# Transformer layer: causal attention with low-rank keys, then top-2 mixture-of-experts

A Trainium2 kernel in raw Bass, and a series of changes to it. Each change is traced through the code, then its result is given.

The kernel runs 8 batches of 512 tokens through 64 attention steps, one step per batch and pair of heads. Every engine has its own program, and named semaphores order the engines. The Tensor engine writes scores, values and the output projection into PSUM, the Vector, Scalar and Pool engines do the softmax, copies and normalisations, and SP stores the residual `X`. Later stages of a batch (`post_*`) are threaded through the steps of the next batch, the last batch's through the slots that follow: they add attention into `X`, normalise, pick two experts per token and scatter the rows to DRAM by expert. Afterwards 71 slots of 128 rows, the first `BROAD` of them in two-slot tiles, go through the expert weights, and Pool adds the results into `out` by indirect DMA.

## The inputs

The reference program's inputs, by name, type and shape:

~~~text
L0_attn_x: float32 [8, 512, 128]
L0_attn_w_kv_down: float32 [128, 128]
L0_attn_w_kv_up: float32 [128, 2048]
L0_attn_w_q: float32 [128, 1024]
L0_attn_w_out: float32 [1024, 128]
L0_ffn_Wr: float32 [128, 8]
L0_ffn_Wg: float32 [8, 128, 512]
L0_ffn_Wu: float32 [8, 128, 512]
L0_ffn_Wd: float32 [8, 512, 128]
~~~

## The kernel

This version passes the check below. Parts that the changes do not touch are left out, as marked.

~~~python
from contextlib import ExitStack
import numpy as np
import concourse.bass as bass
from concourse import mybir
F32 = mybir.dt.float32
F32R = mybir.dt.float32r
BF16 = mybir.dt.bfloat16
I32 = mybir.dt.int32
U32 = mybir.dt.uint32
ALU = mybir.AluOpType
ACT = mybir.ActivationFunctionType
AX = mybir.AxisListType
P = 128
B, T, C = 8, 512, 128
NT = T // P
NH, HD = 16, 64
NP = NH // 2
R = 128
NTOK = B * T
TILES = NTOK // P
RING = 4
E, HID, K = 8, 512, 2
HC = HID // P
STEPS = B * NP
REGION = NTOK
XB = 4
FILLS = NP
ORDER = [1, 0, 2, 3]
POS = {i: k for k, i in enumerate(ORDER)}
ROW = C + 2
PAIR = 2 * P
SLOTS = (NTOK * K + E * (P - 1)) // P
COUNTED = B - 2
WIDE = 17
BROAD = 2 * WIDE
ALL = WIDE + SLOTS - BROAD
SPOTS = 2 * RING
assert COUNTED * T * K - E * (PAIR - 1) > (WIDE - 1) * PAIR
SCALE = HD ** -0.5
DEPTH_SCALE = 12 ** -0.5
EPS = 1e-5
MASKED = -1e30
BIG = 3e38
RANK_COL, TOTAL_COL = 64, 128
FAR = 2 * NTOK
def seen(eng, sem, count):
    if not isinstance(count, int) or count > 0:
        eng.wait_ge(sem, count)
def first_slot(t):
    return 2 * t if t < WIDE else t + WIDE
def tile_of(j):
    return j // 2 if j < BROAD else j - WIDE
def slots_of(t):
    return range(first_slot(t), first_slot(t + 1))
def landings(j):
    return 16 * (j // RING + 1) if j >= 0 else 0
def layer(nc, x, w_down, w_up, w_q, w_out, Wr, Wg, Wu, Wd, out):
    ctx = ExitStack()
    with ctx:
        def sb(name, shape, dt=F32):
            return ctx.enter_context(nc.sbuf_tensor(name, shape, dt))
        def sem(name):
            return ctx.enter_context(nc.semaphore(name))
        rows_dram = nc.dram_tensor("routed_rows", [E * REGION + P, ROW], F32).ap()
        X = sb("X", [P, TILES, C])
        XT = sb("XT", [P, 2, NTOK], F32R)
# ... lines 67 to 71 left out
        PT = sb("PT", [P, 2, NT, NT, P])
# ... lines 73 to 85 left out
        stats = sb("stats", [P, NT, 6])
        mv = sb("mv", [P, NT, 2])
        rstd = sb("rstd", [P, NT])
        power = sb("power", [P, NT])
        eps = sb("eps", [P, NT])
        base_e = sb("base_e", [P, NT])
        outT = sb("outT", [P, T])
        Wr_sb = sb("Wr_sb", [P, E])
        routed = sb("routed", [P, K, NT, ROW])
        idle_bf = sb("idle_bf", [P, T], BF16)
        before_bf = sb("before_bf", [P, P], BF16)
        ones_bf = sb("ones_bf", [P, P], BF16)
        const_i = sb("const_i", [P, P], I32)
# ... lines 99 to 124 left out
        pad_row = sb("pad_row", [P, RING])
        gate_v = sb("gate_v", [P, 1], I32)
        gate_p = sb("gate_p", [P, SPOTS + 1])
        meta_w = sb("meta_w", [P, SPOTS])
        meta_row = sb("meta_row", [P, SPOTS], I32)
        xn_sb = [PT[:, 0, j, i, :] for j, i in ((1, 0), (2, 0), (2, 1), (3, 0))]
        xn2T = outT
        up_hi = Wb[:, :, :]
        up_lo = XT[:, :, :].rearrange("p a n -> p (a n)").rearrange("p (e n) -> p e n", e=E)
        X_flat = X[:, :, :].rearrange("p a n -> p (a n)")
        x_in_tile = [X_flat[:, q * 2 * ROW:(q + 1) * 2 * ROW].rearrange("p (a r) -> p a r", a=2) for q in range(RING)]
        past, jumps = (X_flat[0:1, o:o + SLOTS * (E - 1)].rearrange("p (j e) -> p j e", e=E - 1) for o in (3 * T, 4 * T))
        xT_tile = [xT_sb[:, q, :, :] for q in range(2)]
# ... lines 138 to 150 left out
        low_ps = ctx.enter_context(nc.psum_tensor("low_ps", [P, 2 * T], F32))
        mid_ps = ctx.enter_context(nc.psum_tensor("mid_ps", [P, 2 * T], F32))
        top_ps = ctx.enter_context(nc.psum_tensor("top_ps", [P, 2 * T], F32))
        out_ps = ctx.enter_context(nc.psum_tensor("out_ps", [P, T], F32))
        post_ps = ctx.enter_context(nc.psum_tensor("post_ps", [P, T], F32))
# ... lines 156 to 158 left out
        eo_ps = [low_ps[:, 0:2 * C], out_ps[:, 0:2 * C]]
        def post_bank(b):
            return post_ps[:, :] if b < B - 1 else y_ps
        ROUTING = 21
        SCATTERS = {7: (0, 3), 8: (3, 6), 1: (6, 8)}
        SPLIT_HI = {STEPS - 22: [1], STEPS - 14: [5], STEPS - 3: [0], STEPS - 2: [4, 2], STEPS - 1: [6]}
        SPLIT_LO = {STEPS - 20: [1], STEPS - 12: [5], STEPS - 2: [0]}
        PLAIN, DIRECT = 2, 4
        SPLIT_ORDER = [1, 5, 0, 4, 2, 6, 3, 7]
# ... lines 168 to 185 left out
        def xT_ps(b):
            return post_ps[:, :] if b else low_ps[:, 0:T]
# ... lines 188 to 191 left out
        S = {n: sem(n) for n in (
            "stats_a", "aggr_a", "rstd_a", "xn_done", "xT_ready", "xThi_done", "xTlo_done",
            "idle_set", "wdT_ready", "wdT_copied", "kv_ready", "whi_done", "wlo_done",
            "qk_ready", "qkhi_done", "qklo_done", "v_ready", "v_copied", "s_ready", "max_done", "exp_done", "inv_done", "norm_done",
            "t0_ready", "t1_ready", "t2_ready", "t3_ready", "t0_copied", "t1_copied", "t2_copied", "t3_copied",
            "y_ready", "y_copied", "out_ready",
            "outT_copied", "outT_ready", "x2_done", "stats2", "rstd2", "xn2_done", "xn2T_ready", "xn2T_copied", "rows_copied",
            "logits_ready", "routing", "chosen_done", "gap_done", "gap_exp_done", "ranks_ready", "rows_done", "rows_written", "rows_late", "dest_done", "base_set", "gated",
            "wr_in", "zero_tile", "ffn_up_in", "ffn_down_in", "table_done", "tabling", "split_hi", "split_lo",
            "x_tile_in0", "x_tile_in1", "x_tile_in2", "x_tile_in3", "x_tile_T", "w_plain", "x_plain", "x_hi", "x_lo", "unit_hi", "unit_lo", "unit_copied", "meta_done", "g_ready", "u_ready", "silu_done", "h_done",
            "hT_ready", "hT_copied", "eo_ready", "down_ready", "eo_done", "eo_out0", "eo_out1", "eo_out2", "eo_out3", "x_out", "x_late")}
        block = ctx.enter_context(nc.Block())
        @block.sync
        def _(sp):
# ... lines 206 to 220 left out
            load_x(1)
            sp.dma_start(Wo_sb[:, :, :], w_out.rearrange("(g d) c -> d g c", d=P)).then_inc(wo_in, 16)
            for b in range(2, B):
                load_x(b)
# ... lines 225 to 232 left out
            def store_x(b):
                sp.wait_ge(S["x2_done"], b + 1)
                sp.dma_start(out[b * T:(b + 1) * T, :].rearrange("(t p) c -> p t c", p=P),
                             X[:, b * NT:(b + 1) * NT, :]).then_inc(S["x_out"] if b < COUNTED else S["x_late"], 16)
# ... lines 237 to 260 left out
        def _(pool):
# ... lines 262 to 307 left out
            def post_xn2(b):
                seen(pool, S["rstd2"], 2 * b + 2)
                seen(pool, S["rows_written"], 16 * (K * NT * min(b, COUNTED) + FILLS + 1))
                seen(pool, S["rows_late"], 16 * K * NT * (b - COUNTED))
                for t in range(NT):
                    nc.gpsimd.tensor_scalar(routed[:, 0, t, 0:C], X[:, NT * b + t, :],
                                            mv[:, t, 0:1], rstd[:, t:t + 1], ALU.subtract, ALU.mult).then_inc(S["xn2_done"], 1)
# ... lines 315 to 319 left out
            def post_rstd(b):
                seen(pool, S["stats2"], 8 * b + 8)
                nc.gpsimd.tensor_tensor(rstd[:, 0:NT], mv[:, 0:NT, 1], eps[:, :], ALU.add).then_inc(S["rstd2"], 1)
                seen(pool, S["rstd2"], 2 * b + 1)
                nc.gpsimd.tensor_tensor(rstd[:, 0:NT], rstd[:, 0:NT], power[:, 0:NT], ALU.pow).then_inc(S["rstd2"], 1)
            def post_scatter(b, first, end):
                if first == 0:
                    seen(pool, S["rows_done"], b + 1)
                    nc.gpsimd.tensor_tensor(gate_p[:, SPOTS:SPOTS + 1], eps[:, 0:1], eps[:, 0:1], ALU.add)
                for k, t in [(k, t) for k in range(K) for t in range(NT)][first:end]:
                    nc.gpsimd.indirect_dma_start(
                        out=rows_dram, out_offset=bass.IndirectOffsetOnAxis(ap=row_i[:, k, t:t + 1], axis=0),
                        in_=routed[:, k, t, :], in_offset=None).then_inc(S["rows_written"] if b < COUNTED else S["rows_late"], 16)
# ... lines 333 to 342 left out
            def fill(k):
                n = E * REGION // P // 8 // FILLS
                nc.gpsimd.dma_start(
                    rows_dram[0:E * REGION, :].rearrange("(k p a r) c -> k p a (r c)", k=FILLS, p=P, a=n)[k, :, :, :],
                    W_dn[:, :, :, :].rearrange("p e h c -> p (e h c)")[:, 0:8 * ROW].unsqueeze(1).to_broadcast([P, n, 8 * ROW])
                    ).then_inc(S["rows_written"], 16)
            def step(n, k, pre=None, post=None, fills=False):
                for i in ORDER:
                    norm(n, i)
                if pre is not None and k == 2:
                    pre_rstd(pre)
                    pre_norm(pre)
                if post is not None and k == 3:
                    post_rstd(post)
                    post_xn2(post)
                if fills and k < FILLS:
                    fill(k)
                if post is not None and k in SCATTERS:
                    scatter_at(post, k)
# ... lines 362 to 375 left out
            def scatter_slot(j, landing=None):
# ... lines 377 to 384 left out
                    .then_inc(S["gated"], 1)
                nc.gpsimd.indirect_dma_start(
                    out=out, out_offset=bass.IndirectOffsetOnAxis(ap=meta_row[:, spot:spot + 1], axis=0),
                    in_=eo_sb[spot], in_offset=None, bounds_check=NTOK + RING * P - 1, oob_is_err=True,
                    compute_op=ALU.add).then_inc(S[f"eo_out{q}"], 16)
            def late(j):
                if j == 0:
                    post_rstd(B - 1)
                    post_xn2(B - 1)
                if j == 7:
                    post_gap(B - 1)
                if 12 <= j < 12 + K * NT:
                    post_scatter(B - 1, j - 12, j - 11)
            pool.wait_ge(S["table_done"], 1)
            pool.wait_ge(S["x_out"], 16 * COUNTED)
            for j in range(BROAD):
                scatter_slot(j, landing_of(j) if j >= RING else None)
                late(j)
            pool.wait_ge(S["table_done"], 2)
            pool.wait_ge(S["x_late"], 16 * (B - COUNTED))
            for j in range(BROAD, SLOTS):
                scatter_slot(j, landing_of(j))
        @block.scalar
        def _(act):
            act.wait_ge(S["wdT_ready"], 1)
            nc.scalar.activation(wdT[:, :], post_ps[:, 0:P], ACT.Copy).then_inc(S["wdT_copied"], 1)
            def w_hi(W, half, ps=None):
                if ps is None:
                    act.wait_ge(w_in[f"q{half}"], 16)
                    ps = w_q_sb[:, half * T:(half + 1) * T]
                nc.scalar.activation(W[0][:, half * T:(half + 1) * T], ps, ACT.Copy).then_inc(S["whi_done"], 1)
            def pre_hi(b):
                seen(act, S["xT_ready"], b + 1)
                nc.scalar.activation(XT[:, 0, b * T:(b + 1) * T], xT_ps(b), ACT.Copy).then_inc(S["xThi_done"], 1)
            w_hi(Wq, 0)
            act.wait_ge(S["kv_ready"], 1)
            w_hi(Wk, 0, top_ps[:, 0:T])
            pre_hi(0)
            def qk_hi(n):
                for a in range(2):
                    seen(act, S["qk_ready"], 2 * n + a + 1)
                    nc.scalar.activation(qk_sb[:, 0, a, :], mid_ps[:, a * T:(a + 1) * T], ACT.Copy).then_inc(S["qkhi_done"], 1)
            def y_copy(n):
                seen(act, S["y_ready"], n + 1)
                nc.scalar.activation(y_sb[:, :], y_ps, ACT.Copy).then_inc(S["y_copied"], 1)
            def exps(n, i):
                for h in range(2):
                    seen(act, S["max_done"], 8 * n + 2 * POS[i] + h + 1)
                    nc.scalar.activation(p_at(i, h), p_at(i, h), ACT.Exp, bias=neg_max[:, i, h:h + 1], scale=-1.0,
                                         accum_out=row_sum[:, i, h:h + 1]).then_inc(S["exp_done"], 1)
            def t3_copy(n):
                seen(act, S["t3_ready"], n + 1)
                nc.scalar.activation(pt_sb(3), pt_ps(3), ACT.Copy).then_inc(S["t3_copied"], 1)
            def v_copy(n, half, t, bank=0):
                seen(act, S["v_ready"], n + 1)
                nc.scalar.activation(v_sb[:, half, t, :], mid_ps[:, bank * T:(bank + 1) * T], ACT.Copy).then_inc(S["v_copied"], 1)
            def step(n, k, cur=True, nxt=True, pre=None, post=None, v=True):
                if cur:
                    exps(n, 1)
                    exps(n, 0)
                if post is not None and k == 1:
                    post_out(post)
                if cur:
                    exps(n, 2)
                    exps(n, 3)
                y_copy(n - 1)
                if nxt:
                    qk_hi(n + 1)
                if pre is not None and k == 3:
                    pre_hi(pre)
                if post is not None and k == 4:
                    post_xn2T(post)
                if post is not None and k == 5:
                    post_gap(post)
                if n == STEPS - 1:
                    plain_xT()
                for e in SPLIT_HI.get(n, []):
                    split_hi(e)
                if n == STEPS - 3:
                    plain_weights()
                if v:
                    v_copy(n + 3, (k + 3) % NP // NT, (k + 3) % NT)
                if cur:
                    t3_copy(n)
            def split_hi(e):
                act.wait_ge(S["ffn_up_in"], 32 * E)
                if e in (0, 4):
                    act.wait_ge(S["v_ready"], B * NP)
                if e in (2, 3, 6, 7):
                    act.wait_ge(S["qk_ready"], 2 * STEPS)
                nc.scalar.activation(up_hi[:, e, :], W_ffn[:, e, :], ACT.Copy).then_inc(S["split_hi"], 1)
            def post_out(b):
                seen(act, S["out_ready"], NP * (b + 1))
                nc.scalar.activation(outT[:, :], out_ps[:, :], ACT.Copy).then_inc(S["outT_copied"], 1)
            def post_xn2T(b):
                seen(act, S["xn2T_ready"], b + 1)
                nc.scalar.activation(xn2T[:, :], post_bank(b), ACT.Copy).then_inc(S["xn2T_copied"], 1)
                seen(act, S["xn2_done"], 4 * b + 4)
                nc.scalar.activation(routed[:, 1, :, 0:C], routed[:, 0, :, 0:C], ACT.Copy).then_inc(S["rows_copied"], 1)
            def post_gap(b):
                seen(act, S["gap_done"], b + 1)
                nc.scalar.activation(gap_exp[:, :], gap[:, :], ACT.Exp).then_inc(S["gap_exp_done"], 1)
# ... lines 487 to 508 left out
            def plain_weights():
                act.wait_ge(S["table_done"], 1)
                e = nc.scalar.value_load(table[0:1, 0, 0:1], min_val=0, max_val=E - 1)
                nc.scalar.activation(w_plain, W_ffn[:, bass.ds(e, 1), :].rearrange("p e n -> p (e n)"), ACT.Copy).then_inc(S["w_plain"], 1)
            def plain_xT():
                seen(act, S["x_tile_T"], 1)
                nc.scalar.activation(xT_plain, post_ps[:, 0:PAIR], ACT.Copy).then_inc(S["x_plain"], 1)
            def unit_hi(j):
                e = nc.scalar.value_load(table[0:1, 0, bass.ds(first_slot(tile_of(j)), 1)], min_val=0, max_val=E - 1)
                seen(act, S["s_ready"], NT * STEPS)
                nc.scalar.activation(half_up[j % 2][:, 0, :, :], ffn_halves[:, bass.ds(e, 1), j % 2, :, :].rearrange("p e b n -> p (e b) n"),
                                     ACT.Copy).then_inc(S["unit_hi"], 1)
            def unit_copy(j):
                e = nc.scalar.snap(nc.scalar.value_load(table[0:1, 0, bass.ds(first_slot(tile_of(j)), 1)], min_val=0, max_val=E - 1))
                if j == DIRECT:
                    act.wait_ge(S["split_lo"], E)
                seen(act, S["g_ready"], j - 1)
                seen(act, S["u_ready"], j - 1)
                for part in range(2):
                    nc.scalar.activation(half_up[j % 2][:, part, :, :], up_halves[part][:, bass.ds(e, 1), j % 2, :, :].rearrange("p e b n -> p (e b) n"),
                                         ACT.Copy).then_inc(S["unit_copied"], 1)
            def tile_xT(t):
                n = P * len(slots_of(t))
                seen(act, S["x_tile_T"], t + 1)
                seen(act, S["u_ready"], first_slot(t - 1) if t > 2 else 0)
                nc.scalar.activation(xT_tile[t % 2][:, 0, 0:n], post_ps[:, 0:n], ACT.Copy).then_inc(S["x_hi"], 1)
            def tile_silu(j):
                seen(act, S["g_ready"], j + 1)
                seen(act, S["h_done"], j - 1)
                nc.scalar.activation(silu_sb[j % 2], g_ps[j % 2], ACT.Silu).then_inc(S["silu_done"], 1)
            def tile_hT(j):
                i = j - BROAD
                seen(act, S["hT_ready"], i + 1)
                seen(act, S["eo_ready"], i - 1)
                nc.scalar.activation(hT_sb[i % 2][:, :], out_ps[:, :], ACT.Copy).then_inc(S["hT_copied"], 1)
            def turn(j):
                t = tile_of(j)
# ... lines 546 to 551 left out
                if j > BROAD:
                    tile_hT(j - 1)
                if j < SLOTS:
                    tile_silu(j)
            def late(j):
                if j == 0:
                    post_out(B - 1)
                    split_hi(7)
                if j == 5:
                    post_xn2T(B - 1)
            for k in range(1, NP):
                step(NP * (B - 1) + k, k, nxt=k < NP - 1, post=B - 2, v=k < 5)
            split_hi(3)
            nc.scalar.activation(gap_exp[:, 0:1], eps[:, 0:1], ACT.Silu)
            y_copy(STEPS - 1)
# ... lines 567 to 570 left out
        def _(dve):
            nc.vector.memset(idle_bf[:, :], 0.0).then_inc(S["idle_set"], 1)
            dve.wait_ge(consts, 5)
            def pre_stats(b):
                dve.wait_ge(x_in[b], 16)
                for t in range(NT):
                    nc.vector.bn_stats(stats_a[:, t, :], X[:, NT * b + t, :])\
                        .then_inc(S["stats_a"], 1)
                seen(dve, S["stats_a"], NT * b + NT)
                for t in range(NT):
                    nc.vector.bn_aggr(mv_a[:, t, :], stats_a[:, t, :]).then_inc(S["aggr_a"], 1)
# ... lines 582 to 592 left out
            def w_lo(W, half, count, ps):
                dve.wait_ge(S["whi_done"], count)
                o = slice(half * T, (half + 1) * T)
                nc.vector.tensor_tensor(W[1][:, o], ps, W[0][:, o].bitcast(F32), ALU.subtract).then_inc(S["wlo_done"], 1)
# ... lines 597 to 607 left out
            def inv(n, i):
                seen(dve, S["exp_done"], 8 * n + 2 * POS[i] + 2)
                nc.vector.reciprocal(row_inv[:, i, :], row_sum[:, i, :]).then_inc(S["inv_done"], 1)
# ... lines 611 to 618 left out
            def step(n, k, cur=True, nxt=True, pre=None, post=None):
                if cur:
                    maxes(n, 1)
                    maxes(n, 0)
                    maxes(n, 2)
                    inv(n, 1)
                    maxes(n, 3)
                    inv(n, 0)
                    inv(n, 2)
                for e in SPLIT_LO.get(n, []):
                    split_lo(e)
                if pre is not None and k == 1:
                    pre_stats(pre)
                if n == 2:
                    w_lo(Wq, 1, 6, w_q_sb[:, T:2 * T])
                if post is not None and k == 2:
                    post_x2(post)
                if post is not None and k == 3:
                    post_aggr(post)
                if cur:
                    table_early(n)
                if post is not None and k == 5:
                    post_choose(post)
                if post is not None and k == 7:
                    post_weights(post)
                if cur:
                    inv(n, 3)
                    t_copy(n, 1)
                if nxt:
                    qk_lo(n + 1)
                if cur:
                    t_copy(n, 2)
                    t_copy(n, 0)
                if n == 1:
                    w_lo(Wk, 1, 5, post_ps[:, :])
                if post is not None and k == 2:
                    post_stats(post)
                if pre is not None and k == 3:
                    pre_lo(pre)
                if post is not None and k == 5:
                    post_chosen(post)
                if post is not None and k == 6:
                    post_rows(post)
            tabled = [0]
            def tab(ins):
                tabled[0] += 1
                ins.then_inc(S["tabling"], 1)
                dve.wait_ge(S["tabling"], tabled[0])
            def running_sum(of):
                for k, (a, b) in enumerate(((of, ends[:, 0, :]), (ends[:, 0, :], ends[:, 1, :]), (ends[:, 1, :], ends[:, 0, :]))):
# ... lines 669 to 691 left out
            def order_slots(first, end):
# ... lines 693 to 697 left out
                nc.vector.tensor_copy(table[:, :, first:end], table_f[:, :, first:end]).then_inc(S["table_done"], 1)
            def table_early(n):
                if n == STEPS - 8:
                    dve.wait_ge(S["x_out"], 16 * COUNTED)
# ... lines 702 to 710 left out
                if n == STEPS - 4:
                    tab(nc.vector.tensor_scalar(done[:, 0, 1:1 + E], ends[:, 0, 4:4 + E], float(BROAD), None, ALU.min))
                    tab(nc.vector.tensor_tensor(done[:, 1, 0:E], done[:, 0, 1:1 + E], done[:, 0, 0:E], ALU.subtract))
                    order_slots(0, BROAD)
            def table_late(k):
                first, end = BROAD, SLOTS
                if k == 0:
                    count_rows()
                    count_tiles(tiles_of[:, 1, 4:4 + E])
                if k == 1:
                    tab(nc.vector.tensor_tensor(tiles_of[:, 2, 4:4 + E], tiles_of[:, 1, 4:4 + E], done[:, 1, 0:E], ALU.subtract))
                    running_sum(tiles_of[:, 2, :])
                if k == 2:
                    tab(nc.vector.tensor_tensor(jump[:, 0:E - 1], done[:, 1, 1:E], tiles_of[:, 1, 4:3 + E], ALU.subtract))
                    tab(nc.vector.tensor_scalar(jump[:, 0:E - 1], jump[:, 0:E - 1], float(P), float(REGION), ALU.mult, ALU.add))
                    pass_experts(first, end)
                if k == 3:
                    place_slots(first, end)
                if k == 4:
                    tab(nc.vector.tensor_scalar(jump[:, E - 1:E], done[:, 1, 0:1], float(P), None, ALU.mult))
                    tab(nc.vector.tensor_scalar(table_f[:, 1, first:end], table_f[:, 1, first:end], jump[:, E - 1:E], float(E * REGION),
                                                ALU.add, ALU.min))
                if k == 5:
                    order_slots(first, end)
            def split_lo(e):
                dve.wait_ge(S["split_hi"], SPLIT_ORDER.index(e) + 1)
                nc.vector.tensor_tensor(up_lo[:, e, :], W_ffn[:, e, :], up_hi[:, e, :].bitcast(F32), ALU.subtract)\
                    .then_inc(S["split_lo"], 1)
            def post_x2(b):
                seen(dve, S["outT_ready"], b + 1)
                xs = X[:, 4 * b:4 * b + 4, :].rearrange("p a c -> p (a c)")
                nc.vector.tensor_tensor(xs, post_bank(b), xs, ALU.add).then_inc(S["x2_done"], 1)
            def post_stats(b):
                seen(dve, S["x2_done"], b + 1)
                for t in range(NT):
                    nc.vector.bn_stats(stats[:, t, :], X[:, 4 * b + t, :])\
                        .then_inc(S["stats2"], 1)
            def post_aggr(b):
                seen(dve, S["stats2"], 8 * b + 4)
                for t in range(NT):
                    nc.vector.bn_aggr(mv[:, t, :], stats[:, t, :]).then_inc(S["stats2"], 1)
            def made(b, k):
                seen(dve, S["routing"], ROUTING * b + k)
            def sig(ins):
                ins.then_inc(S["routing"], 1)
            def post_choose(b):
                seen(dve, S["logits_ready"], b + 1)
                ps = post_bank(b)
                sig(nc.vector.tensor_copy(logit[:, :, :].rearrange("p t e -> p (t e)"), ps[:, 0:NT * E]))
                for t in range(NT):
                    sig(nc.vector.max(top[:, t, :], ps[:, t * E:(t + 1) * E]))
                made(b, 5)
                nc.vector.tensor_tensor(gap[:, :], top[:, :, 1], top[:, :, 0], ALU.subtract).then_inc(S["gap_done"], 1)
                for t in range(NT):
                    sig(nc.vector.max_index(top_i[:, t, :], top[:, t, :], logit[:, t, :]))
            def post_chosen(b):
                made(b, 9)
                sig(nc.vector.tensor_copy(top_f[:, :, :], top_i[:, :, 0:K]))
                made(b, 10)
                for k in range(K):
                    sig(nc.vector.tensor_tensor(chosen[:, k, :, :], expert_id[:, :, :],
                                                top_f[:, :, k].unsqueeze(2).to_broadcast([P, NT, E]), ALU.is_equal))
                made(b, 12)
                nc.vector.tensor_tensor(chosen_bf[:, :, :], chosen[:, 0, :, :], chosen[:, 1, :, :], ALU.add)\
                    .then_inc(S["chosen_done"], 1)
            def post_rows(b):
                seen(dve, S["ranks_ready"], b + 1)
                ps = post_bank(b)
                sig(nc.vector.tensor_tensor(pos[:, :, :], ps[:, RANK_COL:RANK_COL + NT * E].rearrange("p (t e) -> p t e", e=E),
                                            base[:, :].unsqueeze(1).to_broadcast([P, NT, E]), ALU.add))
                made(b, 13)
                sig(nc.vector.tensor_tensor(base[:, :], ps[:, TOTAL_COL:TOTAL_COL + E], base[:, :], ALU.add))
                for k in range(K):
                    sig(nc.vector.tensor_tensor(picked[:, k, :, :], chosen[:, k, :, :], pos[:, :, :], ALU.mult))
                made(b, 16)
                sig(nc.vector.tensor_reduce(row_f[:, :, :], picked[:, :, :, :], AX.X, ALU.add))
# ... lines 787 to 833 left out
            def tile_meta(t):
                first, n = first_slot(t), len(slots_of(t))
                spot, q = first % SPOTS, first % RING
                seen(dve, S[f"x_tile_in{t % RING}"], landings(t))
                for j in slots_of(t):
                    seen(dve, S["gated"], j - SPOTS + 1)
                    seen(dve, S[f"eo_out{j % RING}"], landings(j - SPOTS))
                nc.vector.tensor_copy(meta_w[:, spot:spot + n], x_in_tile[t % RING][:, 0:n, C]).then_inc(S["meta_done"], 1)
                nc.vector.scalar_tensor_tensor(meta_row[:, spot:spot + n], x_in_tile[t % RING][:, 0:n, C + 1], float(FAR), pad_row[:, q:q + n],
                                               ALU.add, ALU.min).then_inc(S["meta_done"], 1)
            def tile_h(j):
                seen(dve, S["silu_done"], j + 1)
# ... lines 846 to 869 left out
                    if t:
                        tile_eo(t - 1)
                if j < SLOTS and j == slots_of(t)[-1]:
                    tile_meta(t)
            def late(j):
                if j == 0:
                    split_lo(3)
                if j == 1:
                    post_x2(B - 1)
                if j == 2:
                    split_lo(7)
                    post_stats(B - 1)
                    post_aggr(B - 1)
                if j == 7:
                    post_choose(B - 1)
                if j == 8:
                    post_chosen(B - 1)
                if j == 10:
                    post_rows(B - 1)
                if j == 11:
                    post_weights(B - 1)
                if 12 <= j < 18:
                    table_late(j - 12)
            for k in range(1, NP):
                step(NP * (B - 1) + k, k, nxt=k < NP - 1, post=B - 2)
            for e in (4, 2, 6):
                split_lo(e)
            for j in range(SLOTS + 1):
                turn(j)
                late(j)
        @block.tensor
        def _(pe):
# ... lines 902 to 907 left out
            pe.wait_ge(w_in["down"], 16)
            nc.tensor.transpose(post_ps[:, 0:P], w_down_sb, ident[:, :]).then_inc(S["wdT_ready"], 1)
            idle(out_ps, 3)
            pe.wait_ge(S["wdT_copied"], 1)
            def fold(name, ps, o):
                pe.wait_ge(w_in[name], 16)
                nc.tensor.matmul(ps, wdT[:, :], w_up_sb[:, o:o + T], start=True, stop=True).then_inc(S["kv_ready"], 1)
            def passes(dst, ws, vs, start, stop, **kw):
                nc.tensor.matmul(dst, ws[0], vs[0], start=start, stop=False, **kw)
                nc.tensor.matmul(dst, ws[1], vs[0], start=False, stop=False, **kw)
                return nc.tensor.matmul(dst, ws[0], vs[1], start=False, stop=stop, **kw)
            def pre_T(b, x2=0):
                seen(pe, S["xn_done"], NT * b + NT)
                seen(pe, S["x2_done"], x2)
                for t in range(NT):
                    last = nc.tensor.transpose(xT_ps(b)[:, t * P:(t + 1) * P], xn_sb[t], ident[:, :])
                last.then_inc(S["xT_ready"], 1)
            def project(n, pair, b):
                if n == 0:
                    pe.wait_ge(S["xTlo_done"], 1)
# ... lines 928 to 930 left out
                for a, W in enumerate((Wq, Wk)):
                    last = passes(mid_ps[:, a * T:(a + 1) * T], [w[:, pair * P:(pair + 1) * P] for w in W],
                                  [XT[:, part, b * T:(b + 1) * T] for part in range(2)], True, True)
                    last.then_inc(S["qk_ready"], 1)
            def v_chunk(n, b, half, t, bank=0):
                if half == 0 and t == 0:
                    seen(pe, S["xTlo_done"], b + 1)
                passes(mid_ps[:, bank * T:(bank + 1) * T], [XT[:, a, b * T + t * P:b * T + (t + 1) * P] for a in range(2)],
                       [w[:, half * T:(half + 1) * T] for w in Wv], True, True).then_inc(S["v_ready"], 1)
            def scores(n, i):
                if i == 1:
# ... lines 942 to 948 left out
                for k, (a, b) in enumerate(((0, 0), (0, 1), (1, 0))):
                    for h in range(2):
                        d = slice(h * HD, (h + 1) * HD)
                        last = nc.tensor.matmul(scores_at(i, h), qk_sb[d, a, 0, i * P:(i + 1) * P], qk_sb[d, b, 1, 0:P * (i + 1)],
                                                start=(k == 0), stop=(k == 2))
                last.then_inc(S["s_ready"], 1)
            def transposes(n, i):
                seen(pe, S["norm_done"], NT * n + POS[i] + 1)
                if i == 2:
                    seen(pe, S["t1_copied"], n + 1)
                if i == 0:
                    seen(pe, S["qklo_done"], 2 * min(n + 2, STEPS))
                    seen(pe, S["v_copied"], NT if n == 0 else 0)
                for h in range(2):
                    for j in range(i + 1):
                        last = nc.tensor.transpose(pt_ps(i)[:, h, j, :], p_at(i, h)[:, j * P:(j + 1) * P], ident[:, :])
                last.then_inc(S[f"t{i}_ready"], 1)
            def values(n, pair, cur):
                if cur:
                    seen(pe, S["max_done"], 8 * (n + 1) + 2)
# ... lines 969 to 971 left out
                for j in range(NT):
                    for h in range(2):
                        last = nc.tensor.matmul(y_ps[h * HD:(h + 1) * HD, j * P:T], v_sb[:, half, j, o + h * HD:o + (h + 1) * HD],
                                                PT[:, h, j, j:NT, :].rearrange("p i q -> p (i q)"), start=(j == 0), stop=(j == NT - 1))
                last.then_inc(S["y_ready"], 1)
            def project_out(n, pair):
                seen(pe, S["y_copied"], n + 1)
                nc.tensor.matmul(out_ps[:, :], Wo_sb[:, pair, :], y_sb[:, :], start=(pair == 0), stop=(pair == NP - 1),
                                 skip_group_check=True).then_inc(S["out_ready"], 1)
            def step(m, k, cur=True, nxt=True, pre=None, post=None, v=True):
                n = NP * m + k
                if cur:
                    for i in ORDER:
                        scores(n, i)
                values(n - 1, (k - 1) % NP, cur)
                if nxt:
                    project(n + 1, (k + 1) % NP, m + (k + 1) // NP)
                if cur:
                    transposes(n, 1)
                if post is not None:
                    if k == 1:
                        post_out(post)
                    if k == 4:
                        post_xn2T(post, pre)
                    if k == 6:
                        post_ranks(post)
                if pre is not None and k == 3:
                    pre_T(pre, m)
                project_out(n - 1, (k - 1) % NP)
                if n == STEPS - 1:
                    pe.wait_ge(S["table_done"], 1)
                    seen(pe, S["routing"], ROUTING * (B - 2) + 14)
                    tile_xT(0)
                if cur:
                    transposes(n, 2)
                if v:
                    seen(pe, S["qklo_done"], 2 * n + 3)
                    v_chunk(n + 3, m + (k + 3) // NP, (k + 3) % NP // NT, (k + 3) % NT)
                if cur:
                    transposes(n, 0)
                if post is not None and k == 4:
                    post_logits(post)
                if cur:
                    transposes(n, 3)
            def post_out(b):
                seen(pe, S["outT_copied"], b + 1)
                seen(pe, S["routing"], ROUTING * (b - 1) + 14)
                for t in range(NT):
                    last = nc.tensor.transpose(post_bank(b)[:, t * P:(t + 1) * P], outT[:, t * P:(t + 1) * P], ident[:, :])
                last.then_inc(S["outT_ready"], 1)
            def post_xn2T(b, pre=None):
                seen(pe, S["xn2_done"], 4 * b + 4)
                seen(pe, S["x2_done"], b + 1)
                if pre is not None:
                    seen(pe, S["xTlo_done"], pre + 1)
                for t in range(NT):
                    last = nc.tensor.transpose(post_bank(b)[:, t * P:(t + 1) * P], routed[:, 0, t, 0:C], ident[:, :])
                last.then_inc(S["xn2T_ready"], 1)
            def post_logits(b):
                pe.wait_ge(S["wr_in"], 16)
                seen(pe, S["xn2T_copied"], b + 1)
                for t in range(NT):
                    last = nc.tensor.matmul(post_bank(b)[:, t * E:(t + 1) * E], xn2T[:, t * P:(t + 1) * P], Wr_sb[:, :],
                                            start=True, stop=True)
                last.then_inc(S["logits_ready"], 1)
            def post_ranks(b):
                seen(pe, S["chosen_done"], b + 1)
                ranks = post_bank(b)[:, RANK_COL:RANK_COL + NT * E].rearrange("p (t e) -> p t e", e=E)
                total = post_bank(b)[:, TOTAL_COL:TOTAL_COL + E]
                kw = dict(skip_group_check=True)
                nc.tensor.matmul(ranks, before_bf[:, :], chosen_bf[:, :, :], start=True, stop=True, **kw)
                for t in range(NT - 1):
                    nc.tensor.matmul(ranks[:, t + 1:NT, :], ones_bf[:, :],
                                     chosen_bf[:, t:t + 1, :].to_broadcast([P, NT - 1 - t, E]), start=False, stop=True, **kw)
                for t in range(NT):
                    last = nc.tensor.matmul(total, ones_bf[:, :], chosen_bf[:, t, :], start=False, stop=True, **kw)
                last.then_inc(S["ranks_ready"], 1)
            fold("k0", top_ps[:, 0:T], 0)
            idle(out_ps, 6)
# ... lines 1051 to 1074 left out
                step(0, k, pre=1)
            for m in range(1, B - 1):
                for k in range(1, NP + 1):
                    step(m, k, pre=m + 1, post=m - 1)
            def tile_xT(t):
                seen(pe, S[f"x_tile_in{t % RING}"], landings(t))
                seen(pe, S["x_plain"], min(t, 1))
                seen(pe, S["x_lo"], t - 1)
                for r in range(len(slots_of(t))):
                    last = nc.tensor.transpose(post_ps[:, r * P:(r + 1) * P], x_in_tile[t % RING][:, r, 0:C], ident[:, :])
                last.then_inc(S["x_tile_T"], 1)
            def tile_up(j, dst, part):
                t = tile_of(j)
# ... lines 1088 to 1110 left out
            def tile_g(j):
                weights_in(j)
                seen(pe, S["x_lo"], tile_of(j))
                seen(pe, S["h_done"], j - 1)
                tile_up(j, g_ps[j % 2], 0).then_inc(S["g_ready"], 1)
            def tile_u(j):
                tile_up(j, u_ps[j % 2], 1).then_inc(S["u_ready"], 1)
            def tile_hT(j):
                i = j - BROAD
# ... lines 1120 to 1123 left out
                for k in range(HC):
                    last = nc.tensor.transpose(out_ps[:, k * P:(k + 1) * P], h_sb[j % 2][:, k * P:(k + 1) * P], ident[:, :])
                last.then_inc(S["hT_ready"], 1)
            def wide_down(j, e):
                t, half = tile_of(j), j % 2
                seen(pe, S["h_done"], j + 1)
                if half == 0:
                    seen(pe, S["eo_done"], 2 * (t - 1))
                for c in range(2):
                    for r in range(2):
                        last = nc.tensor.matmul(eo_ps[t % 2][:, r * C:(r + 1) * C], h_sb[half][:, c * PAIR + r * P:c * PAIR + (r + 1) * P],
                                                W_dn[:, bass.ds(e, 1), 2 * half + c, :].rearrange("p a c -> p (a c)"),
                                                start=(half + c + r == 0), stop=(half + c == 2), skip_group_check=True)
                last.then_inc(S["down_ready"], 1)
            def tile_down(j, e):
                i = j - BROAD
                seen(pe, S["hT_copied"], i + 1)
                seen(pe, S["eo_done"], j)
                for k in range(HC):
                    last = nc.tensor.matmul(eo_ps[0][:, 0:C], hT_sb[i % 2][:, k * P:(k + 1) * P],
                                            W_dn[:, bass.ds(e, 1), k, :].rearrange("p a c -> p (a c)"),
                                            start=(k == 0), stop=(k == HC - 1))
                last.then_inc(S["eo_ready"], 1)
            expert_reg = [nc.tensor.alloc_register(f"expert{q}") for q in range(RING)]
            def load_expert(t):
# ... lines 1149 to 1160 left out
                    tile_u(j)
                if ahead:
                    load_expert(t + 1)
                if j:
                    (wide_down if j <= BROAD else tile_down)(j - 1, expert(j - 1))
            def late(j):
                if j == 1:
                    post_out(B - 1)
                if j == 5:
                    post_xn2T(B - 1)
                if j == 6:
                    post_logits(B - 1)
                if j == 9:
                    post_ranks(B - 1)
                if j == BROAD - 2:
                    pe.wait_ge(S["table_done"], 2)
            for k in range(1, NP):
                step(B - 1, k, nxt=k < NP - 1, post=B - 2, v=k < 5)
            load_expert(0)
# ... lines 1180 to 1188 left out
_INS = {"L0_attn_x": (NTOK, C), "L0_attn_w_kv_down": None, "L0_attn_w_kv_up": None, "L0_attn_w_q": None,
        "L0_attn_w_out": None, "L0_ffn_Wr": None, "L0_ffn_Wg": None, "L0_ffn_Wu": None, "L0_ffn_Wd": None}
def kernel(**inputs):
# ... lines 1192 to 1195 left out
    for name, shape in _INS.items():
# ... lines 1197 to 1199 left out
        args.append(nc.dram_tensor(f"in_{name}", a.shape, mybir.dt.from_np(a.dtype), kind="ExternalInput").ap())
    args.append(nc.dram_tensor("out_0", (NTOK + RING * P, C), F32, kind="ExternalOutput").ap())
# ... lines 1202 to 1205 left out
~~~

## The check

Each version is built for the chip and then run in the instruction-level simulator with its race detector on. The run must end, and the outputs must be finite and agree with the reference within bounds. A version can fail by a data race (a PSUM bank conflict among them), a semaphore race, a deadlock, NaN or inf, wrong values, a read of memory that it has not written, or a refusal by the build. The simulator fills memory that was never written with NaN and refuses most reads of bytes that still belong to an earlier tile.

## Change 1, to the kernel above

~~~diff
--- before.py
+++ after.py
@@ -89,7 +89,7 @@
         power = sb("power", [P, NT])
         eps = sb("eps", [P, NT])
         base_e = sb("base_e", [P, NT])
-        outT = sb("outT", [P, T])
+        xn2T = sb("xn2T", [P, T])
         Wr_sb = sb("Wr_sb", [P, E])
         routed = sb("routed", [P, K, NT, ROW])
         idle_bf = sb("idle_bf", [P, T], BF16)
@@ -128,7 +128,6 @@
         meta_w = sb("meta_w", [P, SPOTS])
         meta_row = sb("meta_row", [P, SPOTS], I32)
         xn_sb = [PT[:, 0, j, i, :] for j, i in ((1, 0), (2, 0), (2, 1), (3, 0))]
-        xn2T = outT
         up_hi = Wb[:, :, :]
         up_lo = XT[:, :, :].rearrange("p a n -> p (a n)").rearrange("p (e n) -> p e n", e=E)
         X_flat = X[:, :, :].rearrange("p a n -> p (a n)")
@@ -442,8 +441,6 @@
                 if cur:
                     exps(n, 1)
                     exps(n, 0)
-                if post is not None and k == 1:
-                    post_out(post)
                 if cur:
                     exps(n, 2)
                     exps(n, 3)
@@ -473,9 +470,6 @@
                 if e in (2, 3, 6, 7):
                     act.wait_ge(S["qk_ready"], 2 * STEPS)
                 nc.scalar.activation(up_hi[:, e, :], W_ffn[:, e, :], ACT.Copy).then_inc(S["split_hi"], 1)
-            def post_out(b):
-                seen(act, S["out_ready"], NP * (b + 1))
-                nc.scalar.activation(outT[:, :], out_ps[:, :], ACT.Copy).then_inc(S["outT_copied"], 1)
             def post_xn2T(b):
                 seen(act, S["xn2T_ready"], b + 1)
                 nc.scalar.activation(xn2T[:, :], post_bank(b), ACT.Copy).then_inc(S["xn2T_copied"], 1)
@@ -555,9 +549,8 @@
                     tile_silu(j)
             def late(j):
                 if j == 0:
-                    post_out(B - 1)
                     split_hi(7)
-                if j == 5:
+                if j == 4:
                     post_xn2T(B - 1)
             for k in range(1, NP):
                 step(NP * (B - 1) + k, k, nxt=k < NP - 1, post=B - 2, v=k < 5)
@@ -627,12 +620,12 @@
                     inv(n, 2)
                 for e in SPLIT_LO.get(n, []):
                     split_lo(e)
+                if post is not None and k == 1:
+                    post_x2(post)
                 if pre is not None and k == 1:
                     pre_stats(pre)
                 if n == 2:
                     w_lo(Wq, 1, 6, w_q_sb[:, T:2 * T])
-                if post is not None and k == 2:
-                    post_x2(post)
                 if post is not None and k == 3:
                     post_aggr(post)
                 if cur:
@@ -737,9 +730,9 @@
                 nc.vector.tensor_tensor(up_lo[:, e, :], W_ffn[:, e, :], up_hi[:, e, :].bitcast(F32), ALU.subtract)\
                     .then_inc(S["split_lo"], 1)
             def post_x2(b):
-                seen(dve, S["outT_ready"], b + 1)
+                seen(dve, S["out_ready"], NP * (b + 1))
                 xs = X[:, 4 * b:4 * b + 4, :].rearrange("p a c -> p (a c)")
-                nc.vector.tensor_tensor(xs, post_bank(b), xs, ALU.add).then_inc(S["x2_done"], 1)
+                nc.vector.tensor_tensor(xs, out_ps[:, :], xs, ALU.add).then_inc(S["x2_done"], 1)
             def post_stats(b):
                 seen(dve, S["x2_done"], b + 1)
                 for t in range(NT):
@@ -976,8 +969,12 @@
                 last.then_inc(S["y_ready"], 1)
             def project_out(n, pair):
                 seen(pe, S["y_copied"], n + 1)
-                nc.tensor.matmul(out_ps[:, :], Wo_sb[:, pair, :], y_sb[:, :], start=(pair == 0), stop=(pair == NP - 1),
-                                 skip_group_check=True).then_inc(S["out_ready"], 1)
+                if pair == 0:
+                    seen(pe, S["x2_done"], n // NP)
+                for t in range(NT):
+                    last = nc.tensor.matmul(out_ps[:, t * P:(t + 1) * P], y_sb[:, t * P:(t + 1) * P], Wo_sb[:, pair, :],
+                                            start=(pair + t == 0), stop=(pair == NP - 1), skip_group_check=True)
+                last.then_inc(S["out_ready"], 1)
             def step(m, k, cur=True, nxt=True, pre=None, post=None, v=True):
                 n = NP * m + k
                 if cur:
@@ -989,14 +986,12 @@
                 if cur:
                     transposes(n, 1)
                 if post is not None:
-                    if k == 1:
-                        post_out(post)
                     if k == 4:
                         post_xn2T(post, pre)
                     if k == 6:
                         post_ranks(post)
                 if pre is not None and k == 3:
-                    pre_T(pre, m)
+                    pre_T(pre)
                 project_out(n - 1, (k - 1) % NP)
                 if n == STEPS - 1:
                     pe.wait_ge(S["table_done"], 1)
@@ -1013,15 +1008,10 @@
                     post_logits(post)
                 if cur:
                     transposes(n, 3)
-            def post_out(b):
-                seen(pe, S["outT_copied"], b + 1)
-                seen(pe, S["routing"], ROUTING * (b - 1) + 14)
-                for t in range(NT):
-                    last = nc.tensor.transpose(post_bank(b)[:, t * P:(t + 1) * P], outT[:, t * P:(t + 1) * P], ident[:, :])
-                last.then_inc(S["outT_ready"], 1)
             def post_xn2T(b, pre=None):
                 seen(pe, S["xn2_done"], 4 * b + 4)
-                seen(pe, S["x2_done"], b + 1)
+                if b == B - 2:
+                    seen(pe, S["routing"], ROUTING * (b - 1) + 14)
                 if pre is not None:
                     seen(pe, S["xTlo_done"], pre + 1)
                 for t in range(NT):
@@ -1129,6 +1119,8 @@
                 seen(pe, S["h_done"], j + 1)
                 if half == 0:
                     seen(pe, S["eo_done"], 2 * (t - 1))
+                if j == 2:
+                    seen(pe, S["x2_done"], B)
                 for c in range(2):
                     for r in range(2):
                         last = nc.tensor.matmul(eo_ps[t % 2][:, r * C:(r + 1) * C], h_sb[half][:, c * PAIR + r * P:c * PAIR + (r + 1) * P],
@@ -1164,13 +1156,11 @@
                 if j:
                     (wide_down if j <= BROAD else tile_down)(j - 1, expert(j - 1))
             def late(j):
-                if j == 1:
-                    post_out(B - 1)
+                if j == 4:
+                    post_xn2T(B - 1)
                 if j == 5:
-                    post_xn2T(B - 1)
-                if j == 6:
                     post_logits(B - 1)
-                if j == 9:
+                if j == 8:
                     post_ranks(B - 1)
                 if j == BROAD - 2:
                     pe.wait_ge(S["table_done"], 2)
~~~

The output projection now writes `out_ps` token-major in four matmuls per pair, `post_x2` reads `out_ps` directly, and the `outT` copy and transposes go, with several waits moved. Two things are to be checked: whether each column block of `out_ps` starts fresh at pair 0 and accumulates thereafter under the single `start`, and whether `pre_T` writes `post_ps` only after `post_rows` has read it.

`out_ps` has 512 fp32 columns, the size of one bank, and follows three tensors of two banks each. `start=(pair + t == 0)` is true for one of a batch's 32 matmuls. The Trainium skill's "PSUM — Partial Sum Buffer" says that such a matmul clears the written-bits of the whole bank in the quadrants it writes, here all four, and that a matmul without the flag overwrites where the bit is clear and adds where it is set. So at pair 0 blocks 1 to 3 overwrite, and pairs 1 to 7 add. `seen(pe, S["x2_done"], n // NP)` holds pair 0 until the previous batch's `post_x2` has read the bank.

In step `m`, `pre_T(m + 1)` at `k == 3` overwrites what `post_rows(m - 2)` read at `k == 6` of batch step `m - 1`. There `made(b, 16)` holds the Vector engine until both reads of `ps`, counts 13 and 14, are complete. `post_x2(m - 1)` follows at `k == 1` and raises `x2_done` to `m`. The Tensor engine awaits that `m` in pair 0 of `project_out` at `k == 1`, ahead of `pre_T`.

Verdict: it passes the check.

Result: the version passed the check.

## Change 2, on top of change 1

~~~diff
--- before.py
+++ after.py
@@ -194,7 +194,7 @@
             "qk_ready", "qkhi_done", "qklo_done", "v_ready", "v_copied", "s_ready", "max_done", "exp_done", "inv_done", "norm_done",
             "t0_ready", "t1_ready", "t2_ready", "t3_ready", "t0_copied", "t1_copied", "t2_copied", "t3_copied",
             "y_ready", "y_copied", "out_ready",
-            "outT_copied", "outT_ready", "x2_done", "stats2", "rstd2", "xn2_done", "xn2T_ready", "xn2T_copied", "rows_copied",
+            "x2_done", "stats2", "rstd2", "xn2_done", "xn2T_ready", "xn2T_copied", "rows_copied",
             "logits_ready", "routing", "chosen_done", "gap_done", "gap_exp_done", "ranks_ready", "rows_done", "rows_written", "rows_late", "dest_done", "base_set", "gated",
             "wr_in", "zero_tile", "ffn_up_in", "ffn_down_in", "table_done", "tabling", "split_hi", "split_lo",
             "x_tile_in0", "x_tile_in1", "x_tile_in2", "x_tile_in3", "x_tile_T", "w_plain", "x_plain", "x_hi", "x_lo", "unit_hi", "unit_lo", "unit_copied", "meta_done", "g_ready", "u_ready", "silu_done", "h_done",
@@ -387,15 +387,14 @@
                     in_=eo_sb[spot], in_offset=None, bounds_check=NTOK + RING * P - 1, oob_is_err=True,
                     compute_op=ALU.add).then_inc(S[f"eo_out{q}"], 16)
             def late(j):
-                if j == 0:
-                    post_rstd(B - 1)
-                    post_xn2(B - 1)
-                if j == 7:
+                if j == 6:
                     post_gap(B - 1)
-                if 12 <= j < 12 + K * NT:
-                    post_scatter(B - 1, j - 12, j - 11)
+                if 11 <= j < 11 + K * NT:
+                    post_scatter(B - 1, j - 11, j - 10)
             pool.wait_ge(S["table_done"], 1)
             pool.wait_ge(S["x_out"], 16 * COUNTED)
+            post_rstd(B - 1)
+            post_xn2(B - 1)
             for j in range(BROAD):
                 scatter_slot(j, landing_of(j) if j >= RING else None)
                 late(j)
~~~

Two semaphores are dropped, and the Pool engine's last-batch `post_rstd` and `post_xn2` move ahead of its slot loop, with `post_gap` and `post_scatter` one slot earlier. Two things are to be checked: whether the `stats2` and `rows_late` counts they await can be reached before any `scatter_slot` has run, and whether `post_gap` and `post_scatter` get their inputs without needing a later `scatter_slot`.

`post_rstd(B - 1)` awaits `stats2` at 64, 8 increments for each of 8 batches. The last 8 come from `post_stats` and `post_aggr` in Vector's `late(2)`. `post_xn2(B - 1)` awaits `rows_late` at 128; batch 7's own scatters start at `j == 11`, so these are batch 6's eight. The one slot call that used to stand in front is `scatter_slot(0)`, whose printed increments are `gated` and `eo_out0`. Vector's `tile_meta` asks for `gated` at `j - 7` and landings of slot `j - 8`, first positive at slot 8, in turn 9, well behind `late(2)`. Both counts are reachable.

`post_gap` now follows `scatter_slot(6)`, and `gap` is written by `post_choose` in Vector's `late(7)`. Up to turn 7 `tile_meta` covers slots 0 to 7, whose `gated` and `eo_out` counts are not positive, so `seen` skips them.

`post_scatter` starts after `scatter_slot(11)` and awaits `rows_done` at 8. Vector's last row stage, `post_weights`, is at `late(11)`. Until then `tile_meta` asks for at most `gated` 4 and the landing of slot 3, and Pool issues slots 0 to 11 before it awaits `rows_done`.

Verdict: it passes the check.

Result: the version passed the check.

## Change 3, on top of change 2

~~~diff
--- before.py
+++ after.py
@@ -627,8 +627,6 @@
                     w_lo(Wq, 1, 6, w_q_sb[:, T:2 * T])
                 if post is not None and k == 3:
                     post_aggr(post)
-                if cur:
-                    table_early(n)
                 if post is not None and k == 5:
                     post_choose(post)
                 if post is not None and k == 7:
@@ -651,6 +649,7 @@
                     post_chosen(post)
                 if post is not None and k == 6:
                     post_rows(post)
+                table_early(n)
             tabled = [0]
             def tab(ins):
                 tabled[0] += 1
@@ -865,23 +864,23 @@
                     tile_meta(t)
             def late(j):
                 if j == 0:
+                    post_x2(B - 1)
                     split_lo(3)
                 if j == 1:
-                    post_x2(B - 1)
+                    post_stats(B - 1)
+                    post_aggr(B - 1)
                 if j == 2:
                     split_lo(7)
-                    post_stats(B - 1)
-                    post_aggr(B - 1)
+                if j == 6:
+                    post_choose(B - 1)
                 if j == 7:
-                    post_choose(B - 1)
-                if j == 8:
                     post_chosen(B - 1)
+                if j == 9:
+                    post_rows(B - 1)
                 if j == 10:
-                    post_rows(B - 1)
-                if j == 11:
                     post_weights(B - 1)
-                if 12 <= j < 18:
-                    table_late(j - 12)
+                if 11 <= j < 17:
+                    table_late(j - 11)
             for k in range(1, NP):
                 step(NP * (B - 1) + k, k, nxt=k < NP - 1, post=B - 2)
             for e in (4, 2, 6):
@@ -908,9 +907,9 @@
                 nc.tensor.matmul(dst, ws[0], vs[0], start=start, stop=False, **kw)
                 nc.tensor.matmul(dst, ws[1], vs[0], start=False, stop=False, **kw)
                 return nc.tensor.matmul(dst, ws[0], vs[1], start=False, stop=stop, **kw)
-            def pre_T(b, x2=0):
+            def pre_T(b):
                 seen(pe, S["xn_done"], NT * b + NT)
-                seen(pe, S["x2_done"], x2)
+                seen(pe, S["routing"], ROUTING * (b - 3) + 14)
                 for t in range(NT):
                     last = nc.tensor.transpose(xT_ps(b)[:, t * P:(t + 1) * P], xn_sb[t], ident[:, :])
                 last.then_inc(S["xT_ready"], 1)
~~~

`table_early` moves to the end of the Vector step, most last-batch Vector stages run one slot earlier, and `pre_T` waits on `routing` instead of `x2_done`. Two things are to be checked: whether `table_done` is reached without the Vector engine waiting on an engine that awaits it, and whether the `routing` count in `pre_T` covers the last `post_rows` read of the `post_ps` contents being overwritten.

The first `table_done` comes from `order_slots(0, BROAD)` at `n == STEPS - 4`, step 60. What now stands in front of it in that step is `inv(60, 3)`, the `t_copy` calls and `qk_lo(61)`. Scalar's `exps(60, 3)` and `qk_hi(61)` and Tensor's transposes of step 60 and `project(61)` belong to step 60. The printed awaiters come later: Scalar's `plain_weights` in step 61, Tensor's wait in step 63, Pool's ahead of its slot loop. The waits in `tab` are on `tabling`, which Vector raises itself. In the late stages `post_rows` at 9 still precedes `table_late(0)` at 11. No circle forms.

`pre_T(m + 1)` awaits `routing` at 21(m − 2) + 14. A batch raises 9 counts in `post_choose` and 3 in `post_chosen`; in `post_rows` count 13 is `pos` and count 14 is `base`, its two reads of `ps`. Vector's queue is strict FIFO, so the count covers both. For `m` of 0 and 1 it is negative, and no `post_rows` has come before. For `m` of 2 it is 14, batch 0, whose `post_rows` belongs to batch step 1, already behind.

Verdict: it passes the check.

Result: the version passed the check.

## Change 4, to the kernel above

~~~diff
--- before.py
+++ after.py
@@ -555,9 +555,8 @@
                     tile_silu(j)
             def late(j):
                 if j == 0:
-                    post_out(B - 1)
                     split_hi(7)
-                if j == 5:
+                if j == 4:
                     post_xn2T(B - 1)
             for k in range(1, NP):
                 step(NP * (B - 1) + k, k, nxt=k < NP - 1, post=B - 2, v=k < 5)
@@ -627,6 +626,8 @@
                     inv(n, 2)
                 for e in SPLIT_LO.get(n, []):
                     split_lo(e)
+                if post is not None and k == 1:
+                    post_x2(post)
                 if pre is not None and k == 1:
                     pre_stats(pre)
                 if n == 2:
~~~

The Scalar engine's last-batch `post_out` call is removed and its `post_xn2T` comes one slot earlier, while the Vector step gains a `post_x2` call at `k == 1`. Two things are to be checked: whether `outT_copied` reaches the count that the Tensor engine's `post_out(B - 1)` awaits, and whether `post_x2` adds into `X` and raises `x2_done` exactly once per batch.

Scalar's `post_out(b)` adds 1 to `outT_copied` per call. At `k == 1` it runs for `post`, which ends at `B - 2`, so batches 0 to 6 give seven increments. The call taken out of `late(0)` was batch 7's. Tensor's `post_out(B - 1)`, in `late(1)`, awaits 8, a count that is never reached. That wait lies behind all the attention steps, however, and an earlier fault is met first.

`post_x2(post)` already stood at `k == 2`, and the diff adds a call at `k == 1` without removing it. For batch 0 these are steps 9 and 10. In step 9 Vector awaits `outT_ready` at 1, adds into `X[:, 0:4, :]` and raises `x2_done` to 1. SP's `store_x(0)` awaits exactly that 1 and starts a DMA that reads the same columns; it raises `x_out` only on completion.

In step 10 the second call finds `outT_ready` at 1 already, its only wait, and writes those columns again without awaiting `x_out`. The write races the DMA's read of `X`, and attention is also added twice.

Verdict: it fails with a data race.

Result: the version failed with a data race.

~~~text
RaceCondition: Single-core race (core 0)
WRITE(X) without proper synchronization with prior op READ(X) that updates x_out to 16, but this WRITE only waited on x_out >= 0. The prior op is SDMA packets on HWDGE queue of SP (qSPDynamicHW) engines 0,1,2,3,4,5,6,7,8,9,10,11,12,13,14,15 (#41 on engine 0).
Prior Instruction I-96 :  SP DMACopy wait:S[x2_done]>=1 out=[dt.float32@out_0_set:[[128, 128], [16384, 4], [1, 128]]] in=[dt.float32@X_set:[[4096, 128], [128, 4], [1, 128]]] queue=qSPDynamicHW mode=Copy oob_is_err=True cce_op=AluOpType.bypass single_packet=False ant_dge_precooked=True  update:S[x_out]+=16
[cut]
~~~

## Change 5, to the kernel above

~~~diff
--- before.py
+++ after.py
@@ -31,7 +31,7 @@
 PAIR = 2 * P
 SLOTS = (NTOK * K + E * (P - 1)) // P
 COUNTED = B - 2
-WIDE = 17
+WIDE = 16
 BROAD = 2 * WIDE
 ALL = WIDE + SLOTS - BROAD
 SPOTS = 2 * RING
@@ -516,6 +516,8 @@
             def unit_hi(j):
                 e = nc.scalar.value_load(table[0:1, 0, bass.ds(first_slot(tile_of(j)), 1)], min_val=0, max_val=E - 1)
                 seen(act, S["s_ready"], NT * STEPS)
+                seen(act, S["g_ready"], j - 1)
+                seen(act, S["u_ready"], j - 1)
                 nc.scalar.activation(half_up[j % 2][:, 0, :, :], ffn_halves[:, bass.ds(e, 1), j % 2, :, :].rearrange("p e b n -> p (e b) n"),
                                      ACT.Copy).then_inc(S["unit_hi"], 1)
             def unit_copy(j):
@@ -1078,7 +1080,7 @@
                     step(m, k, pre=m + 1, post=m - 1)
             def tile_xT(t):
                 seen(pe, S[f"x_tile_in{t % RING}"], landings(t))
-                seen(pe, S["x_plain"], min(t, 1))
+                seen(pe, S["x_plain"], t)
                 seen(pe, S["x_lo"], t - 1)
                 for r in range(len(slots_of(t))):
                     last = nc.tensor.transpose(post_ps[:, r * P:(r + 1) * P], x_in_tile[t % RING][:, r, 0:C], ident[:, :])
~~~

`WIDE` falls from 17 to 16, `unit_hi` gains waits on `g_ready` and `u_ready`, and the Tensor engine's `tile_xT` waits for `x_plain` to reach `t`. Two things are to be checked: whether `x_plain` is incremented often enough for every tile's wait, and whether the last wide tile's result in its `eo_ps` bank is read before `tile_hT` writes `out_ps`.

`x_plain` is raised by `plain_xT`, which Scalar's `step` calls under `if n == STEPS - 1`; that step runs once, so the count becomes 1. The old wait, `min(t, 1)`, asked for no more. Now Tensor's `tile_xT(0)` asks for 0, `tile_xT(1)` for 1 and `tile_xT(2)` for 2. Scalar's copy for a later tile, its own `tile_xT(t)`, raises `x_hi` instead.

Tensor therefore parks before tile 2's transposes, with `x_tile_T` at 2 from tiles 0 and 1. Scalar's `tile_xT(2)` awaits `x_tile_T` at 3, which only those transposes would give, so the engine that raises `x_plain` waits on Tensor while Tensor waits on `x_plain`. The engines fed by these two run dry, and the run cannot end.

With `WIDE = 16` the last wide tile is 15, and `eo_ps[15 % 2]` lies in `out_ps`. The printed wait that covers its read, `eo_done` at 32 in `tile_down(32)`, also needs `hT_copied` and so stands behind `tile_hT(32)`. Whether a left-out line closes that gap does not matter here, because Tensor stops at tile 2.

Verdict: it deadlocks.

Result: the version deadlocked.

~~~text
DeadlockException: Deadlock detected!
simulate(): machine quiescent with 8 timeline(s) still parked — deadlock:
  Core 0: PE is stuck at I-14899 (EventSemaphore, just before kernel.py:1086): x_plain (Sem186) is 1 and must be >= 2. Everything found on this core that adds to it has run; ACT I-4741 (Activation, kernel.py:515) is the last in program order.
  Core 0: ACT is stuck at I-4808 (Activation, kernel.py:536): x_tile_T (Sem184) is 2 and must be >= 3. PE I-14901 (Matmult, kernel.py:1086) would add 1, but comes 2 instructions after I-14899, where PE is stuck; 52 more instructions would add to it.
[cut]
~~~

## Change 6, on top of change 2

~~~diff
--- before.py
+++ after.py
@@ -865,23 +865,23 @@
                     tile_meta(t)
             def late(j):
                 if j == 0:
+                    post_x2(B - 1)
                     split_lo(3)
                 if j == 1:
-                    post_x2(B - 1)
+                    post_stats(B - 1)
+                    post_aggr(B - 1)
                 if j == 2:
                     split_lo(7)
-                    post_stats(B - 1)
-                    post_aggr(B - 1)
+                if j == 6:
+                    post_choose(B - 1)
                 if j == 7:
-                    post_choose(B - 1)
-                if j == 8:
                     post_chosen(B - 1)
+                if j == 9:
+                    post_rows(B - 1)
                 if j == 10:
-                    post_rows(B - 1)
-                if j == 11:
                     post_weights(B - 1)
-                if 12 <= j < 18:
-                    table_late(j - 12)
+                if 11 <= j < 17:
+                    table_late(j - 11)
             for k in range(1, NP):
                 step(NP * (B - 1) + k, k, nxt=k < NP - 1, post=B - 2)
             for e in (4, 2, 6):
@@ -968,12 +968,8 @@
                 last.then_inc(S["y_ready"], 1)
             def project_out(n, pair):
                 seen(pe, S["y_copied"], n + 1)
-                if pair == 0:
-                    seen(pe, S["x2_done"], n // NP)
-                for t in range(NT):
-                    last = nc.tensor.matmul(out_ps[:, t * P:(t + 1) * P], y_sb[:, t * P:(t + 1) * P], Wo_sb[:, pair, :],
-                                            start=(pair + t == 0), stop=(pair == NP - 1), skip_group_check=True)
-                last.then_inc(S["out_ready"], 1)
+                nc.tensor.matmul(out_ps[:, :], Wo_sb[:, pair, :], y_sb[:, :], start=(pair == 0), stop=(pair == NP - 1),
+                                 skip_group_check=True).then_inc(S["out_ready"], 1)
             def step(m, k, cur=True, nxt=True, pre=None, post=None, v=True):
                 n = NP * m + k
                 if cur:
~~~

Most last-batch Vector stages run one slot earlier, and `project_out` returns to one matmul per pair with `Wo_sb` stationary and no `x2_done` wait. Two things are to be checked: whether the layout `project_out` leaves in `out_ps` matches the layout of `X` that `post_x2` adds it to, and whether `post_x2` has read `out_ps` before the next batch's pair 0 overwrites it.

A matmul computes `lhsT.T @ rhs`. With `Wo_sb[:, pair, :]` stationary and `y_sb` moving, `out_ps` holds channels on partitions and tokens along columns. `X[:, 4 * b:4 * b + 4, :]` holds tokens on partitions and (tile, channel) along columns. Both are 128 by 512, so no shape is refused, but `post_x2` adds a transposed layout. Those wrong values would show only in the outputs, after the run.

`out_ready` reaches 8 with `project_out(7, 7)`. Vector's step 9 then runs `maxes(9, 3)`, `inv(9, 0)`, `inv(9, 2)` and `post_x2(0)`, which reads `out_ps`. Tensor's `project_out(8, 0)` writes that bank once `y_copied` is 9. That count is Scalar's `y_copy(8)`, which follows `exps(9, 3)`, which awaits `maxes(9, 3)`. Tensor is thus ordered behind `maxes(9, 3)` but not behind the read; the deleted `x2_done` wait, here at 1, was what reached it.

The Trainium skill's "PSUM — Partial Sum Buffer" states that two engines on one bank and quadrant are not arbitrated and raise an error. The write races the read at batch 1's first pair.

Verdict: it fails with a data race.

Result: the version failed with a data race.

~~~text
PsumBankConflict: PSUM bank conflict (core 0): PE WRITE(out_ps) and the earlier DVE READ(out_ps) both use PSUM bank 6, partitions 0-31, and nothing orders them: the earlier instruction is DVE instruction #280 and engine PE is only synchronized with DVE instructions through #277. Two engines may not access one 2048-byte PSUM bank within the same 32-partition quadrant at the same time, reads included and whether or not their bytes overlap (here partitions 0-127 on DVE and 0-127 on PE): the bank is one single-ported RAM per partition and the hardware does not arbitrate. On trn2 the NEFF runs to completion and NRT reports TRAINIUM_NC_ERROR_TYPE_PSUM_COLLISION (NRT_EXEC_COMPLETED_WITH_ERR, code 1004), a colliding read can return corrupted data and a colliding Activation or DVE write is mostly dropped; measured for every pairing of a PE write, an Activation read or write and a DVE read or write in one block, clean across quadrants and across banks. Order the two with a semaphore wait, or put them on different banks. (neuron-cc's scheduler fences such pairs, in a pass concourse does not run; Tile serializes the accesses to each PSUM bank.)
[cut]
~~~
